# A change to a kernel

A Trainium2 kernel in raw Bass. Each change is traced through the code before it is run; then its result is given, and at the end why.

## The inputs

From the reference program:

~~~python
kernel_name = 'mk_cond_seq_d2_seqx_r4_5d80af'
~~~

The reference program's inputs, by name, type and shape:

~~~text
x: float32 [4, 512, 288]
cond_1152: float32 [4, 288]
L0_cond_w_mod: float32 [288, 1728]
L0_cond_b_mod: float32 [1728]
L0_cond_w_qkv: float32 [288, 864]
L0_cond_b_qkv: float32 [864]
L0_cond_g_q: float32 [18]
L0_cond_g_k: float32 [18]
L0_cond_w_proj: float32 [288, 288]
L0_cond_b_proj: float32 [288]
L0_cond_w1: float32 [288, 1152]
L0_cond_b1: float32 [1152]
L0_cond_w2: float32 [1152, 288]
L0_cond_b2: float32 [288]
L1_cond_w_adaln: float32 [288, 1728]
L1_cond_b_adaln: float32 [1728]
L1_cond_w_qkv: float32 [288, 864]
L1_cond_b_qkv: float32 [864]
L1_cond_w_proj: float32 [288, 288]
L1_cond_b_proj: float32 [288]
L1_cond_w_gate: float32 [288, 4]
L1_cond_w1: float32 [4, 288, 1152]
L1_cond_b1: float32 [4, 1152]
L1_cond_w2: float32 [4, 1152, 288]
L1_cond_b2: float32 [4, 288]
~~~

## The kernel

This version passes the check below. Parts that the changes do not touch are left out, as marked.

~~~python
from contextlib import ExitStack
import concourse.bass as bass
from concourse import mybir
F32 = mybir.dt.float32
F32R = mybir.dt.float32r
ALU = mybir.AluOpType
ACT = mybir.ActivationFunctionType
AX = mybir.AxisListType.X
P = 128
B = 4
NB = 512
TB = NB // P
T = B * TB
C = 288
CR = C - 2 * P
NH = 16
HD = C // NH
HG = 4
NG = NH // HG
GC = HG * HD
# ... lines 21 to 26 left out
M_ROW = 3 * HD
def f(ap):
    return ap.bitcast(F32)
PAIRS = [(0, 0), (1, 1), (0, 2), (1, 3), (2, 0), (3, 1), (4, 4)]
# ... lines 31 to 39 stand in the diff
        rounds = B - 2
        self.uses, self.start, n = {}, {}, 0
        for section, uses, times in (
                ("before", self.PREPARED, 1),
                ("first", [u for u in self.BODY if u not in self.OUTPUT], 1),
                ("loop", self.BODY, rounds),
                ("last", [u for u in self.BODY if u not in self.PREPARED], 1),
                ("after", self.OUTPUT, 1)):
            self.uses[section], self.start[section] = uses, n
            n += len(uses) * times
    def at(self, use, where):
        section, b = where
        n = self.start[section] + self.uses[section].index(use)
        turn = n // 2 + 1
        if section == "loop":
            turn = b * (len(self.BODY) // 2) + (turn - len(self.BODY) // 2)
        return n % 2, turn
ORDER = BankOrder()
# ... lines 58 to 64 left out
def setup(nc, sem, sb, pb, L, S, first):
# ... lines 66 to 68 left out
    with ctx:
# ... lines 70 to 168 left out
        def _(dve):
# ... lines 170 to 175 left out
            dve.tensor_copy(pick[:, :, :], S["ident"][0:B, 0:B].unsqueeze(2).to_broadcast([B, B, P])
# ... lines 177 to 193 left out
        def _(pe):
# ... lines 195 to 213 left out
            for v, part in enumerate((0, 1, 3, 4)):
                for k, rows in ((0, P), (1, P), (2, CR)):
                    at = 16 + (3 * v + k) * 4
                    pe.transpose(ps_small[0:rows, 0, at:at + 4],
# ... lines 218 to 228 left out
def attention(nc, sem, sb, pb, L, S):
    l = L["l"]
    head_norm = l == 0
    X, ident = S["X"], S["ident"]
    Wqkv, Wproj, modT, gates = S["Wqkv"], S["Wproj"], S["modT"], S["gates"]
    SCALE = float(HD) ** -0.5
    ctx = ExitStack()
    with ctx:
        def t(name, shape, dt=F32):
            return sb(ctx, f"{name}_a{l}", shape, dt)
# ... lines 239 to 248 left out
        XS = t("XS", [P, 5, NB], F32R)
        qk = t("qk", [P, 2, QKW])
# ... lines 251 to 257 stand in the diff
        QKN = t("QKN", [P, TB, 2 * NG, HD, HG])
        v_in = t("v_in", [P, TB, C])
        V = t("V", [P, TB, NH, HD + 1])
        src = t("src", [GC, 4, NB], F32R)
        zero_row = t("zero_row", [NH, P], F32R)
        STK = [t(f"STK{g}", [KS_ROWS, 2, HG, NB], F32R) for g in range(NG)]
        neg_max = t("neg_max", [P, HG * TB])
# ... lines 265 to 271 stand in the diff
        ps_ring = pb(ctx, f"ps_ring{l}", [P, 3, 512], F32)
        ps_out = pb(ctx, f"ps_out{l}", [P, 512], F32)
# ... lines 274 to 286 left out
        full = [s("full0"), s("full1")]
        free = [s("free0"), s("free1")]
# ... lines 289 to 291 left out
        cen_done = s("cen_done")
# ... lines 293 to 299 left out
        v_done = s("v_done")
# ... lines 301 to 308 left out
        ot_done = s("ot_done")
        rden_done = s("rden_done")
        o_hi = s("o_hi")
        y_gated = s("y_gated")
        x_done = s("x_done")
# ... lines 314 to 318 left out
        SCORES = HG * TB
# ... lines 320 to 324 left out
        def _(pe):
            def fill(use, where):
                k, n = ORDER.at(use, where)
                if not isinstance(n, int) or n > 1:
                    pe.wait_ge(free[k], n - 1)
                return ps_shared[:, k, :], full[k]
            def transposes(use, where, rows, tile):
                ps, filled = fill(use, where)
                for i in range(TB):
                    mm = pe.transpose(ps[0:rows, P * i:P * i + P], tile(i), ident[:, :])
                mm.then_inc(filled, 1)
            def x_transposes(where, nb, uses):
                pe.wait_ge(xn_done, nb * TB + TB)
                for c, (use, rows) in enumerate((("xA", P), ("xB", P), ("xC", CR))):
                    if use in uses:
                        transposes(use, where, rows, lambda i: xn[:, i, P * c:P * c + rows])
            def o_transposes(where):
                for c, (use, rows) in enumerate((("oA", P), ("oB", P), ("oC", CR))):
                    transposes(use, where, rows, lambda i: ON[:, i, P * c:P * c + rows])
            def qk_transposes(where, g):
                for s_, name in enumerate("qk"):
                    transposes(f"{name}{g}", where, GC,
                               lambda i: QKN[:, i, NG * s_ + g, :, :].rearrange("p d j -> p (d j)"))
            def out_transposes(where, b, g):
                pe.wait_ge(ot_done, b * NG + (g + 1))
                transposes(f"o{g}", where, P, lambda i: OT[:, P * i:P * i + P])
            def qkv(where, nb, i):
                if i == 0:
                    pe.wait_ge(xs_hi, nb * 4 + 4)
                    pe.wait_ge(xs_lo, nb * 2 + 2)
                    pe.wait_ge(xs_lo_rest, nb + 1)
                for h in range(2):
                    ps, filled = fill(f"qkv{i}{'ab'[h]}", where)
                    for n, (w, x) in enumerate(PAIRS):
                        r = rows_of(w)
                        mm = pe.matmul(ps[:, 0:HALF], XS[0:r, x, P * i:P * i + P],
# ... lines 361 to 371 stand in the diff
                        mm = pe.matmul(ps[:, 0:C], XS[0:r, x, P * i:P * i + P], Wproj[0:r, w, :],
                                       start=(n == 0), stop=(n == len(PAIRS) - 1))
                    mm.then_inc(filled, 1)
            def max_scores(g, j, i):
                pe.matmul(ps_max[:, (i * HG + j) % 2, :], STK[g][:, 0, j, P * i:P * i + P],
                          STK[g][:, 1, j, :], start=True, stop=True).then_inc(max_full, 1)
            def exp_scores(b, g, n):
                i, j = divmod(n, HG)
                if n >= 3:
                    pe.wait_ge(ring_done, events(b, g) + (n - 2))
                elif n == 1:
                    pe.wait_ge(ring_done, events(b, g))
                elif n == 0 and not (isinstance(b, int) and b == 0 and g == 0):
# ... lines 385 to 387 left out
            def max_rows(n_groups, before):
                pe.wait_ge(max_done, n_groups * SCORES)
                if before is not None:
                    pe.wait_ge(ring_done, before)
                pe.transpose(ps_ring[0:SCORES, SCORES % 3, 0:P], neg_max[:, :], ident[:, :]
                             ).then_inc(ring_full, 1)
            def values(b, g, i):
                for j in range(HG):
                    pe.wait_ge(ring_done, events(b, g) + (HG * i + j + 1))
                    mm = pe.matmul(ps_out[32 * j:32 * j + HD + 1, :], V[:, i, HG * g + j, :],
                                   probs[:, i % 2, j, :], start=(i == 0), stop=(i == TB - 1))
                mm.then_inc(pv_done, 1)
            def batch(section, b):
                where, nb = (section, b), b + 1
                prepares, projects = section != "last", section != "first"
                for g in range(NG):
                    ahead = (g + 1) % NG
                    has_ahead = g < NG - 1 or prepares
                    pe.wait_ge(m_loaded, b * (16 * NG) + (16 * g + 16))
                    for i in range(TB):
                        for j in range(HG):
                            n = HG * i + j
                            exp_scores(b, g, n)
                            if has_ahead:
                                if n == 0:
                                    pe.wait_ge(loaded[ahead],
                                               (nb if ahead == 0 else b) * LOADS + FIRST_LOADS)
# ... lines 415 to 449 stand in the diff
                qkv(before, 0, i)
            pe.wait_ge(qkn_done, TB)
            for g in range(NG - 1):
                qk_transposes(before, g)
            pe.wait_ge(inited, 2)
            pe.wait_ge(loaded[0], FIRST_LOADS)
            for i in range(TB):
                for j in range(HG):
                    if i * HG + j >= 2:
                        pe.wait_ge(max_done, i * HG + j - 1)
                    max_scores(0, j, i)
            max_rows(1, None)
            batch("first", 0)
            with pe.Fori(1, B - 1) as b:
                batch("loop", b)
            batch("last", B - 1)
# ... lines 466 to 472 stand in the diff
                if isinstance(nb, int) and nb <= 1:
                    act.wait_ge(coef_done, nb + 1)
                if isinstance(nb, int) and nb == 1:
                    k, n = ORDER.at("xC", ("before", None))
                    act.wait_ge(full[k], n)
                elif not isinstance(nb, int):
                    act.wait_ge(x_done, nb - 2)
                    act.sem_inc(parted, 1)
                for i in range(TB):
                    one = bass.ds(nb * TB + i, 1)
                    act.activation(xn[:, i:i + 1, :], X[:, one, :], ACT.Identity,
# ... lines 484 to 492 stand in the diff
                    act.activation(XS[:, c, :], xt[:, c, :], ACT.Copy).then_inc(xs_hi, 1)
                k, n = ORDER.at("xC", where)
                act.wait_ge(free[k], n)
                act.activation(XS[0:CR, 4, :], xt_rest[:, :], ACT.Copy).then_inc(xs_hi, 1)
                act.activation(XS[2 * CR:3 * CR, 4, :], xt_rest[:, :], ACT.Copy).then_inc(xs_hi, 1)
            def squares(nb, i):
                if head_norm:
                    if not (isinstance(nb, int) and nb == 0 and i == 0):
                        act.wait_ge(h_var_done, nb * TB + i)
                    act.wait_ge(cen_done, nb * TB + (i + 1))
                    act.activation(qk_sq[:, :], qk_cen[:, i % 2, :], ACT.Square).then_inc(sq_done, 1)
            def qk_hi(where, nb, g):
                first = isinstance(nb, int) and nb == 0
                if g >= 1:
                    act.wait_ge(loaded[g - 1], nb * LOADS + FIRST_LOADS)
                elif not first:
                    act.wait_ge(loaded[NG - 1], (nb - 1) * LOADS + FIRST_LOADS)
                for name in "qk":
                    k, n = ORDER.at(f"{name}{g}", where)
                    act.wait_ge(full[k], n)
# ... lines 513 to 520 left out
            def o_hi_parts(where):
                for c, (use, rows) in enumerate((("oA", P), ("oB", P), ("oC", CR))):
                    k, n = ORDER.at(use, where)
                    act.wait_ge(full[k], n)
                    if c < 2:
                        act.activation(XS[:, c, :], ps_shared[:, k, :], ACT.Copy).then_inc(o_hi, 1)
                    else:
                        for at in (0, 2 * CR):
                            act.activation(XS[at:at + CR, 4, :], ps_shared[0:CR, k, :], ACT.Copy
                                           ).then_inc(o_hi, 1)
            def batch(section, b):
                where, nb = (section, b), b + 1
                prepares, projects = section != "last", section != "first"
                if prepares:
                    normalise(nb)
                for g in range(NG):
                    for i in range(TB):
                        if i >= 2:
                            act.wait_ge(pv_done, b * (NG * TB) + (TB * g + i - 1))
                        for j in range(HG):
                            n = HG * i + j
# ... lines 542 to 563 stand in the diff
            normalise(0)
            x_hi(before)
            for i in range(TB):
                squares(0, i)
            for g in range(NG - 1):
                qk_hi(before, 0, g)
            max_rows(0, 0)
            batch("first", 0)
            with act.Fori(1, B - 1) as b:
                batch("loop", b)
            batch("last", B - 1)
            o_hi_parts(("after", None))
        @block.vector
        def _(dve):
            def coefficients(n, tiles):
                for i in tiles:
# ... lines 580 to 582 left out
                for i in tiles:
                    mv = dve.bn_aggr(mean_var[:, i, :], stats[:, i, :])
                mv.then_inc(mv_done, 1)
            def modulate(where, nb, uses):
                for c, use in enumerate(("xA", "xB", "xC")):
                    if use in uses:
                        k, n = ORDER.at(use, where)
                        dst = xt_rest[:, :] if c == 2 else xt[:, c, :]
                        rows = CR if c == 2 else P
                        dve.wait_ge(full[k], n)
                        dve.sem_inc(parted, 1)
                        dve.tensor_scalar(dst, ps_shared[0:rows, k, :],
                                          modT[0:rows, 1, c, bass.ds(nb, 1)],
                                          modT[0:rows, 0, c, bass.ds(nb, 1)],
                                          ALU.mult, ALU.add).then_inc(free[k], 1)
            def x_lo_rest(nb):
                dve.wait_ge(xs_hi, nb * 4 + 4)
                dve.tensor_tensor(XS[CR:2 * CR, 4, :], xt_rest[:, :], f(XS[0:CR, 4, :]),
                                  ALU.subtract).then_inc(xs_lo_rest, 1)
            def qkv(where, nb, i):
# ... lines 603 to 608 stand in the diff
                                      ALU.add).then_inc(free[ka], 1)
                else:
                    dve.tensor_tensor(
                        QKN[:, i, 0:cut, :, :].rearrange("p g d j -> p g j d"),
                        ps_shared[:, ka, 0:HALF].rearrange("p (g j d) -> p g j d", g=cut, j=HG),
                        bias[:, 0:HALF].rearrange("p (g j d) -> p g j d", g=cut, j=HG),
                        ALU.add).then_inc(free[ka], 1)
                dve.wait_ge(full[kb], nb_)
                rest = QKW - HALF
                if head_norm:
                    dve.tensor_tensor(qk[:, i % 2, HALF:QKW], ps_shared[:, kb, 0:rest],
                                      bias[:, HALF:QKW], ALU.add).then_inc(qk_done, 1)
                else:
                    dve.tensor_tensor(
                        QKN[:, i, cut:2 * NG, :, :].rearrange("p g d j -> p g j d"),
                        ps_shared[:, kb, 0:rest].rearrange("p (g j d) -> p g j d", g=2 * NG - cut, j=HG),
                        bias[:, HALF:QKW].rearrange("p (g j d) -> p g j d", g=2 * NG - cut, j=HG),
                        ALU.add).then_inc(qkn_done, 1)
                if where[0] != "before":
                    dve.wait_ge(v_done, nb)
                dve.tensor_tensor(v_in[:, i, :], ps_shared[:, kb, rest:HALF], bias[:, QKW:3 * C],
                                  ALU.add).then_inc(free[kb], 1)
                if head_norm:
                    n = nb * TB + (i + 1)
                    dve.wait_ge(qk_done, n)
# ... lines 634 to 642 stand in the diff
                if not isinstance(n, int) or n > 1:
                    dve.wait_ge(h_v_done, n - 1)
                dve.wait_ge(sq_done, n)
                dve.reduce_sum(h_var[:, :], qk_sq[:, :].rearrange("p (h d) -> p h d", d=HD),
                               AX).then_inc(h_var_done, 1)
            def head_gain(nb, i):
                dve.wait_ge(cen_scaled, nb * TB + (i + 1))
                for s_ in range(2):
                    gn = dve.tensor_tensor(
                        QKN[:, i, NG * s_:NG * s_ + NG, :, :].rearrange("p g d j -> p g j d"),
                        qk_cen[:, i % 2, C * s_:C * s_ + C].rearrange("p (g j d) -> p g j d", g=NG, j=HG),
                        S["gain"][:, s_, :].unsqueeze(1).unsqueeze(1).to_broadcast([P, NG, HG, HD]),
                        ALU.mult)
                gn.then_inc(qkn_done, 1)
            def qk_lo(where, nb, g):
                for s_, name in enumerate("qk"):
                    k, _ = ORDER.at(f"{name}{g}", where)
                    dve.wait_ge(hi_done, nb * (2 * NG) + (2 * g + s_ + 1))
                    dve.tensor_tensor(src[:, LO_OF[name], :], ps_shared[0:GC, k, :],
                                      f(src[:, HI_OF[name], :]), ALU.subtract).then_inc(free[k], 1)
            def maxima(n, done):
                dve.wait_ge(max_full, done + (n + 1))
                dve.reduce_max(neg_max[:, (n % HG) * TB + n // HG:(n % HG) * TB + n // HG + 1],
                               ps_max[:, n % 2, :], AX, negate=True).then_inc(max_done, 1)
# ... lines 667 to 681 stand in the diff
                    k, _ = ORDER.at(use, where)
                    dve.wait_ge(o_hi, ob * 4 + (c + 1))
                    dve.tensor_tensor(XS[:, 2 + c, :], ps_shared[:, k, :], f(XS[:, c, :]),
                                      ALU.subtract).then_inc(free[k], 1)
                k, _ = ORDER.at("oC", where)
# ... lines 687 to 694 stand in the diff
                                      ALU.add).then_inc(free[k], 1)
            def batch(section, b):
                where, nb = (section, b), b + 1
                prepares, projects = section != "last", section != "first"
                for g in range(NG):
                    for i in range(TB):
# ... lines 701 to 740 stand in the diff
            dve.memset(f(zero_row[:, :]), 0.0)
            dve.memset(f(STK[0][:, 0, :, :]), 0.0)
            dve.memset(f(STK[0][:, 1, :, :]), 1.0).then_inc(inited, 1)
            modulate(before, 0, ("xA", "xB", "xC"))
            x_lo_rest(0)
# ... lines 746 to 750 left out
            for i in range(TB):
                qkv(before, 0, i)
                if head_norm and i >= 1:
                    head_squares(0, i - 1)
                    head_gain(0, i - 1)
            if head_norm:
                head_squares(0, TB - 1)
                head_gain(0, TB - 1)
            for g in range(NG - 1):
                qk_lo(before, 0, g)
            for n in range(SCORES):
                maxima(n, 0)
            batch("first", 0)
            with dve.Fori(1, B - 1) as b:
                batch("loop", b)
# ... lines 766 to 772 stand in the diff
                pool.wait_ge(mv_done, n + 1)
                pool.tensor_scalar(var_eps[:, tiles, :], mean_var[:, tiles, 1:2], EPS, 1.0,
                                   ALU.add, ALU.mult)
                pool.tensor_scalar(neg_mean[:, tiles, :], mean_var[:, tiles, 0:1], -1.0, 1.0,
                                   ALU.mult, ALU.mult).then_inc(ve_done, 1)
                pool.wait_ge(ve_done, n + 1)
                pool.tensor_tensor(rstd[:, tiles, :], var_eps[:, tiles, :],
                                   S["neg_half"][:, tiles].unsqueeze(2), ALU.pow).then_inc(rstd_done, 1)
                pool.wait_ge(rstd_done, n + 1)
                pool.tensor_tensor(neg_mean_rstd[:, tiles, :], neg_mean[:, tiles, :], rstd[:, tiles, :],
                                   ALU.mult).then_inc(coef_done, 1)
# ... lines 784 to 788 left out
            def centre(where, nb, i):
                n = nb * TB + i
                pool.wait_ge(h_mean_done, n + 1)
                if where[0] != "before" or i >= 2:
                    pool.wait_ge(qkn_done, n - 1)
# ... lines 794 to 800 stand in the diff
                pool.wait_ge(h_var_done, n)
                pool.sem_inc(parted, 1)
                pool.tensor_scalar(h_v[:, :], h_var[:, :], 1.0 / HD, EPS, ALU.mult, ALU.add
# ... lines 804 to 808 left out
                pool.tensor_tensor(
                    qk_cen[:, i % 2, :].rearrange("p (h d) -> p h d", d=HD),
                    qk_cen[:, i % 2, :].rearrange("p (h d) -> p h d", d=HD),
                    h_rstd[:, :].unsqueeze(2).to_broadcast([P, 2 * NH, HD]),
                    ALU.mult).then_inc(cen_scaled, 1)
            def copy_v(where, nb):
                k, n = ORDER.at("qkv3b", where)
                pool.wait_ge(free[k], n)
                if where[0] != "before":
                    pool.wait_ge(pv_done, nb * (NG * TB))
                    pool.sem_inc(parted, 1)
                pool.tensor_scalar(V[:, :, :, 0:HD].rearrange("p i h d -> p (i h) d"),
                                   v_in[:, :, :].rearrange("p i (h d) -> p (i h) d", d=HD),
                                   1.0, 1.0, ALU.mult, ALU.mult).then_inc(v_done, 1)
            def add_output(where, ob):
                for i in range(TB):
                    k, n = ORDER.at(f"proj{i}", where)
                    pool.wait_ge(free[k], n)
                pool.sem_inc(parted, 1)
                gate = gates[:, 0, bass.ds(ob, 1), :]
                pool.tensor_tensor(y[:, :, :], y[:, :, :], gate.to_broadcast([P, TB, C]), ALU.mult
                                   ).then_inc(y_gated, 1)
                pool.wait_ge(y_gated, ob + 1)
                pool.sem_inc(parted, 1)
                x_batch = X[:, bass.ds(ob * TB, TB), :]
                pool.tensor_tensor(x_batch, x_batch, y[:, :, :], ALU.add).then_inc(x_done, 1)
            def batch(section, b):
# ... lines 836 to 852 stand in the diff
            coefficients(1, slice(TB, T))
            if head_norm:
                for i in range(TB):
                    centre(("before", None), 0, i)
                    scale_heads(0, i)
            pool.wait_ge(v_ones, 1)
            copy_v(("before", None), 0)
            batch("first", 0)
            with pool.Fori(1, B - 1) as b:
                batch("loop", b)
            batch("last", B - 1)
            add_output(("after", None), B - 1)
        @block.sync
        def _(sp):
            def stacks(where, g):
                for name in "qk":
                    k, n = ORDER.at(f"{name}{g}", where)
                    sp.wait_ge(free[k], n)
                    sp.sem_inc(parted, 1)
                for at, parts in enumerate(PARTS):
                    for s_, part in enumerate(parts):
                        sp.dma_start(f(STK[g][HD * at:HD * at + HD, s_, :, :]), f(src[:, part, :])
                                     ).then_inc(loaded[g], 16)
# ... lines 876 to 880 left out
            def batch(section, b):
                where = (section, b)
# ... lines 883 to 897 stand in the diff
                    sp.wait_ge(inited, 2)
                stacks(("before", None), g)
            max_row(0, 1)
            batch("first", 0)
            with sp.Fori(1, B - 1) as b:
                batch("loop", b)
            batch("last", B - 1)
def mlp(nc, sem, sb, pb, L, S):
# ... lines 906 to 908 left out
    with ctx:
        def t(name, shape, dt=F32):
            return sb(ctx, f"{name}_m{l}", shape, dt)
# ... lines 912 to 971 left out
        x_done = s("x_done")
# ... lines 973 to 975 left out
        NPIECES = 3 + len(RUNS)
        PIECE_DMAS = [1, 1, 3, 1, 1, 1]
        def arrived(e, n):
            slot = n % 2
            before = sum(PIECE_DMAS[m] for m in range(NPIECES) if m % 2 == slot) * e
            return slot, 16 * (before + sum(PIECE_DMAS[m] for m in range(n + 1) if m % 2 == slot))
        block = ctx.enter_context(nc.Block())
        @block.sync
        def _(sp):
            for e in range(E):
                w1, w2 = L["w1"][e], L["w2"][e]
                for n in range(NPIECES):
# ... lines 988 to 992 left out
                    elif n == 2:
# ... lines 994 to 1001 left out
            if L["out"] is not None:
                for b in range(B):
                    sp.wait_ge(x_done, ((E - 1) * B + b + 1) * TB)
# ... lines 1005 to 1030 left out
        def _(pool):
            def coefficients(nb):
# ... lines 1033 to 1035 left out
                pool.tensor_scalar(var_eps[:, :, :], mean_var[:, :, 1:2], EPS, 1.0, ALU.add, ALU.mult)
                pool.tensor_scalar(neg_mean[:, :, :], mean_var[:, :, 0:1], -1.0, 1.0, ALU.mult, ALU.mult
                                   ).then_inc(ve_done, 1)
                pool.wait_ge(ve_done, nb + 1)
                pool.tensor_tensor(rstd[:, :, :], var_eps[:, :, :],
                                   S["neg_half"][:, 0:TB].unsqueeze(2), ALU.pow).then_inc(rstd_done, 1)
                pool.wait_ge(rstd_done, nb + 1)
                pool.tensor_tensor(neg_mean_rstd[:, :, :], neg_mean[:, :, :], rstd[:, :, :],
                                   ALU.mult).then_inc(coef_done, 1)
# ... lines 1045 to 1054 left out
            for e in range(1, E):
                if e >= 2:
                    pool.wait_ge(y_full, (e - 1) * B * TB)
                for n in range(NPIECES):
                    split_piece(pool, e, n, lambda hi, src: pool.tensor_scalar(hi, src, 1.0, 1.0, ALU.mult, ALU.mult))
        @block.scalar
        def _(act):
# ... lines 1062 to 1068 left out
            def x_hi(b):
                cols = slice(NB * b, NB * b + NB)
                for c in range(2):
                    act.wait_ge(ln_free, LN_USES * b + c + 1)
                    act.activation(XS[:, c, cols], xt[:, c, :], ACT.Copy).then_inc(xs_hi, 1)
                act.wait_ge(ln_free, LN_USES * b + 3)
                act.activation(XS[0:CR, 4, cols], xt_rest[:, :], ACT.Copy).then_inc(xs_hi, 1)
                act.activation(XS[2 * CR:3 * CR, 4, cols], xt_rest[:, :], ACT.Copy).then_inc(xs_hi, 1)
# ... lines 1077 to 1088 left out
            x_hi(0)
            for b in range(B):
# ... lines 1091 to 1093 left out
                for c in range(NHC):
                    gelu(b, 0, c)
                    if c == 2 and b + 1 < B:
                        x_hi(b + 1)
# ... lines 1098 to 1102 left out
        def _(dve):
# ... lines 1104 to 1118 left out
            def modulated(b):
# ... lines 1120 to 1123 left out
                for c, rows in enumerate((P, P, CR)):
                    dst = xt_rest[:, :] if c == 2 else xt[:, c, :]
                    dve.wait_ge(ln_full, LN_USES * b + c + 1)
                    dve.tensor_scalar(dst, ps_ln[0:rows, :], modT[0:rows, 3, c, b:b + 1],
                                      modT[0:rows, 2, c, b:b + 1], ALU.mult, ALU.add
# ... lines 1129 to 1133 left out
            def route(b):
# ... lines 1135 to 1142 left out
                for e in range(4):
# ... lines 1144 to 1146 left out
                    step = dve.tensor_scalar(rank[:, :, e], beats[:, n, :], sign, start, ALU.mult, ALU.add)
# ... lines 1148 to 1154 left out
                dve.tensor_tensor(shifted[:, :, :], logits[:, :, :],
                                  best[:, :].unsqueeze(2).to_broadcast([P, TB, 4]), ALU.subtract
                                  ).then_inc(shifted_done, 1)
                dve.wait_ge(ex_done, b + 1)
                link(dve.scalar_tensor_tensor(out=picked[:, :, :], in0=rank[:, :, :], scalar=2.0,
                                              in1=ex[:, :, :], op0=ALU.is_lt, op1=ALU.mult))
# ... lines 1161 to 1180 left out
            def accumulate(i, e, b):
# ... lines 1182 to 1185 left out
                for k in range(TB):
                    dve.wait_ge(y_free, i * TB + (k + 1))
                    dve.sem_inc(parted, 1)
                    dve.tensor_tensor(y[:, k:k + 1, :], y[:, k:k + 1, :], gates[:, 1, bass.ds(b, 1), :],
                                      ALU.mult).then_inc(y_gated, 1)
                for k in range(TB):
# ... lines 1192 to 1194 left out
                    if E > 1:
                        dve.scalar_tensor_tensor(out=x_tile, in0=y[:, k:k + 1, :],
                                                 scalar=cw[:, bass.ds(b * TB + k, 1), e:e + 1],
                                                 in1=x_tile, op0=ALU.mult, op1=ALU.add
                                                 ).then_inc(x_done, 1)
                    else:
                        dve.tensor_tensor(x_tile, x_tile, y[:, k:k + 1, :], ALU.add).then_inc(x_done, 1)
# ... lines 1202 to 1223 left out
        def _(pe):
            def x_transposes(b):
                pe.wait_ge(xn_done, TB * b + TB)
                for c, rows in enumerate((P, P, CR)):
                    n = LN_USES * b + c
                    if n >= 1:
                        pe.wait_ge(ln_free, n)
                    for i in range(TB):
                        mm = pe.transpose(ps_ln[0:rows, P * i:P * i + P],
                                          xn[:, i, P * c:P * c + rows], ident[:, :])
                    mm.then_inc(ln_full, 1)
# ... lines 1235 to 1238 left out
            def route_logits(b):
                if E > 1:
                    pe.wait_ge(ln_free, LN_USES * b + 3)
                    for i in range(TB):
                        at = P * (TB * b + i)
# ... lines 1244 to 1370 left out
~~~

## The check

Each version is built for the chip and then run in the instruction-level simulator with its race detector on. The run must end, and the outputs must be finite and agree with the reference within bounds. A version can fail by a data race, a semaphore race, a deadlock, NaN or inf, wrong values, a read of memory that it has not written, or a refusal by the build. The simulator fills memory that was never written with NaN and refuses most reads of bytes that still belong to an earlier tile.

## Change 1, to the kernel above

~~~diff
--- before.py
+++ after.py
@@ -31,9 +31,9 @@
 def rows_of(plane):
     return 96 if plane == 4 else P
 class BankOrder:
-    BODY = (["q3", "k3", "xA", "xB", "xC", "oA", "oB", "oC", "proj0", "proj1", "proj2", "proj3"]
-            + ["qkv0a", "qkv0b", "o0", "qkv1a", "qkv1b", "qkv2a", "qkv2b", "o1", "qkv3a", "qkv3b"]
-            + ["q0", "k0", "o2", "q1", "k1", "q2", "k2", "o3"])
+    BODY = (["xA", "xB", "xC", "q3", "k3", "qkv0a", "qkv0b", "qkv1a", "qkv1b"]
+            + ["qkv2a", "qkv2b", "qkv3a", "qkv3b", "oA", "oB", "oC", "o0", "proj0", "proj1", "o1"]
+            + ["q0", "k0", "proj2", "proj3", "o2", "q1", "k1", "q2", "k2", "o3"])
     OUTPUT = ["oA", "oB", "oC", "proj0", "proj1", "proj2", "proj3"]
     PREPARED = [u for u in BODY if u[0] in "xqk" and u not in ("q3", "k3")]
     def __init__(self):
@@ -251,7 +251,7 @@
         qk_cen = t("qk_cen", [P, 2, QKW])
         qk_sq = t("qk_sq", [P, QKW])
         h_sum = t("h_sum", [P, 2 * NH])
-        h_mean = t("h_mean", [P, 2 * NH])
+        h_mean = t("h_mean", [P, TB, 2 * NH])
         h_var = t("h_var", [P, 2 * NH])
         h_v = t("h_v", [P, 2 * NH])
         h_rstd = t("h_rstd", [P, 2 * NH])
@@ -265,7 +265,7 @@
         neg_max_rows = t("neg_max_rows", [HG * TB, P], F32R)
         probs = t("probs", [P, 2, HG, NB])
         OT = t("OT", [P, NB])
-        rden = t("rden", [P, TB, HG])
+        rden = t("rden", [P, NG, TB, HG])
         ON = t("ON", [P, TB, C])
         ps_shared = pb(ctx, f"ps_shared{l}", [P, 2, 512], F32)
         ps_max = pb(ctx, f"ps_max{l}", [P, 2, 512], F32)
@@ -361,11 +361,11 @@
                                        Wqkv[0:r, w, HALF * h:HALF * h + HALF],
                                        start=(n == 0), stop=(n == len(PAIRS) - 1))
                     mm.then_inc(filled, 1)
-            def project(where):
+            def project(where, tiles):
                 for use in ("oA", "oB", "oC"):
                     k, n = ORDER.at(use, where)
                     pe.wait_ge(free[k], n)
-                for i in range(TB):
+                for i in tiles:
                     ps, filled = fill(f"proj{i}", where)
                     for n, (w, x) in enumerate(PAIRS):
                         r = rows_of(w)
@@ -415,35 +415,40 @@
                                 if n >= 2:
                                     pe.wait_ge(max_done, b * (NG * SCORES) + (SCORES * (g + 1) + n - 1))
                                 max_scores(ahead, j, i)
-                        if (g, i) == (0, 0):
+                        if prepares and (g, i) == (0, 0):
+                            x_transposes(where, nb, ("xA", "xB"))
+                        if prepares and (g, i) == (0, 1):
+                            x_transposes(where, nb, ("xC",))
+                        if (g, i) == (0, 2):
                             qk_transposes(where, NG - 1)
-                            if prepares:
-                                x_transposes(where, nb, ("xA", "xB"))
-                        if (g, i) == (0, 1):
-                            if prepares:
-                                x_transposes(where, nb, ("xC",))
-                            if projects:
-                                o_transposes(where)
-                            pe.wait_ge(v_done, b + 1)
-                        if (g, i) == (0, 2) and projects:
-                            project(where)
-                        if (g, i) == (2, 3) and prepares:
+                        if prepares and (g, i) in ((0, 3), (1, 0), (1, 1)):
+                            qkv(where, nb, {(0, 3): 0, (1, 0): 2, (1, 1): 3}[g, i])
+                        if projects and (g, i) == (1, 2):
+                            o_transposes(where)
+                        if (g, i) == (1, 3):
+                            out_transposes(where, b, 0)
+                        if prepares and (g, i) == (2, 2):
                             pe.wait_ge(qkn_done, nb * TB + TB)
                             qk_transposes(where, 0)
-                        if (g, i) == (3, 1) and prepares:
+                        if prepares and (g, i) == (3, 1):
                             qk_transposes(where, 1)
+                        if (g, i) == (0, 1):
+                            pe.wait_ge(v_done, b + 1)
                         if i >= 1:
                             values(b, g, i - 1)
                     if has_ahead:
                         max_rows(b * NG + (g + 2), events(b, g) + (SCORES - 2))
                     values(b, g, TB - 1)
-                    if g < 2 and prepares:
-                        qkv(where, nb, 2 * g)
-                    if g == NG - 1 and prepares:
-                        qk_transposes(where, 2)
-                    out_transposes(where, b, g)
-                    if g < 2 and prepares:
-                        qkv(where, nb, 2 * g + 1)
+                    if g == 0:
+                        if prepares:
+                            qkv(where, nb, 1)
+                        pe.wait_ge(ot_done, b * NG + 1)
+                    else:
+                        if projects and g < NG - 1:
+                            project(where, (2 * g - 2, 2 * g - 1))
+                        if prepares and g == NG - 1:
+                            qk_transposes(where, 2)
+                        out_transposes(where, b, g)
             before, after = ("before", None), ("after", None)
             x_transposes(before, 0, ("xA", "xB", "xC"))
             for i in range(TB):
@@ -466,7 +471,7 @@
             k, n = ORDER.at(f"o{NG - 1}", ("last", B - 1))
             pe.wait_ge(free[k], n)
             o_transposes(after)
-            project(after)
+            project(after, range(TB))
         @block.scalar
         def _(act):
             def normalise(nb):
@@ -484,9 +489,6 @@
                                    bias=neg_mean_rstd[:, one, :], scale=rstd[:, one, :]
                                    ).then_inc(xn_done, 1)
             def x_hi(where):
-                if where[0] == "loop":
-                    k, n = ORDER.at("proj3", where)
-                    act.wait_ge(full[k], n)
                 for c, use in enumerate(("xA", "xB")):
                     k, n = ORDER.at(use, where)
                     act.wait_ge(free[k], n)
@@ -542,22 +544,26 @@
                             act.wait_ge(ring_full, events(b, g) + (n + 1))
                             act.activation(probs[:, i % 2, j, :], ps_ring[:, n % 3, :], ACT.Exp,
                                            scale=SCALE).then_inc(ring_done, 1)
-                        if (g, i) == (0, 0):
+                        if prepares and (g, i) == (0, 1):
+                            x_hi(where)
+                        if (g, i) == (0, 2):
                             qk_hi(where, b, NG - 1)
-                        if (g, i) == (0, 1) and projects:
+                        if prepares and (g, i) == (1, 0):
+                            squares(nb, 1)
+                        if projects and (g, i) == (1, 2):
                             o_hi_parts(where)
-                        if (g, i) == (0, 3) and prepares:
-                            x_hi(where)
-                        if g in (1, 2) and i < 2 and prepares:
-                            squares(nb, 2 * (g - 1) + i)
-                        if (g, i) == (2, 3) and prepares:
+                        if prepares and (g, i) == (1, 3):
+                            squares(nb, 2)
+                        if prepares and (g, i) == (2, 2):
                             qk_hi(where, nb, 0)
-                        if (g, i) == (3, 1) and prepares:
+                        if prepares and (g, i) == (3, 1):
                             qk_hi(where, nb, 1)
                     if g < NG - 1 or prepares:
                         max_rows(events(b, g) + SCORES, b * NG + (g + 1))
                     act.wait_ge(pv_done, b * (NG * TB) + (TB * g + TB))
                     act.activation(OT[:, :], ps_out[:, :], ACT.Copy).then_inc(ot_done, 1)
+                    if g in (0, 1) and prepares:
+                        squares(nb, (0, 3)[g])
                     if g == NG - 1 and prepares:
                         qk_hi(where, nb, 2)
             before = ("before", None)
@@ -603,6 +609,8 @@
                 (ka, na), (kb, nb_) = (ORDER.at(f"qkv{i}{h}", where) for h in "ab")
                 cut = HALF // GC
                 bias = S["bqkv"]
+                if head_norm and (where[0] != "before" or i >= 2):
+                    dve.wait_ge(cen_done, nb * TB + (i - 1))
                 dve.wait_ge(full[ka], na)
                 if head_norm:
                     dve.tensor_tensor(qk[:, i % 2, 0:HALF], ps_shared[:, ka, 0:HALF], bias[:, 0:HALF],
@@ -634,9 +642,7 @@
                     dve.reduce_sum(h_sum[:, :], qk[:, i % 2, :].rearrange("p (h d) -> p h d", d=HD),
                                    AX).then_inc(h_sum_done, 1)
                     dve.wait_ge(h_sum_done, n)
-                    if where[0] != "before" or i > 0:
-                        dve.wait_ge(cen_done, n - 1)
-                    dve.tensor_scalar(h_mean[:, :], h_sum[:, :], 1.0 / HD, None, ALU.mult
+                    dve.tensor_scalar(h_mean[:, i, :], h_sum[:, :], 1.0 / HD, None, ALU.mult
                                       ).then_inc(h_mean_done, 1)
             def head_squares(nb, i):
                 n = nb * TB + (i + 1)
@@ -667,15 +673,12 @@
             def normalise_out(where, b, g):
                 k, n = ORDER.at(f"o{g}", where)
                 ps = ps_shared[:, k, :].rearrange("p (i j r) -> p i j r", i=TB, j=HG)
-                if (where[0], g) == ("last", NG - 1):
-                    before_k, before_n = ORDER.at(f"o{g - 1}", where)
-                    dve.wait_ge(free[before_k], before_n)
                 dve.wait_ge(full[k], n)
-                dve.reciprocal(rden[:, :, :].unsqueeze(3), ps[:, :, :, HD:HD + 1]).then_inc(rden_done, 1)
+                dve.reciprocal(rden[:, g, :, :].unsqueeze(3), ps[:, :, :, HD:HD + 1]).then_inc(rden_done, 1)
                 dve.wait_ge(rden_done, b * NG + (g + 1))
                 dve.tensor_tensor(ON[:, :, GC * g:GC * g + GC].rearrange("p i (j d) -> p i j d", j=HG),
                                   ps[:, :, :, 0:HD],
-                                  rden[:, :, :].unsqueeze(3).to_broadcast([P, TB, HG, HD]),
+                                  rden[:, g, :, :].unsqueeze(3).to_broadcast([P, TB, HG, HD]),
                                   ALU.mult).then_inc(free[k], 1)
             def o_lo_parts(where, ob):
                 for c, use in enumerate(("oA", "oB")):
@@ -687,8 +690,8 @@
                 dve.wait_ge(o_hi, ob * 4 + 4)
                 dve.tensor_tensor(XS[CR:2 * CR, 4, :], ps_shared[0:CR, k, :], f(XS[0:CR, 4, :]),
                                   ALU.subtract).then_inc(free[k], 1)
-            def projected(where):
-                for i in range(TB):
+            def projected(where, tiles):
+                for i in tiles:
                     k, n = ORDER.at(f"proj{i}", where)
                     dve.wait_ge(full[k], n)
                     dve.tensor_tensor(y[:, i, :], ps_shared[:, k, 0:C], S["bproj"][:, :],
@@ -701,40 +704,47 @@
                         if g < NG - 1 or prepares:
                             for j in range(HG):
                                 maxima(HG * i + j, b * (NG * SCORES) + SCORES * (g + 1))
-                        if (g, i) == (0, 0):
+                        if prepares and (g, i) == (0, 0):
+                            modulate(where, nb, ("xA", "xB"))
+                        if prepares and (g, i) == (0, 1):
+                            modulate(where, nb, ("xC",))
+                        if (g, i) == (0, 2):
+                            if prepares:
+                                x_lo_rest(nb)
                             qk_lo(where, b, NG - 1)
-                            if prepares:
-                                modulate(where, nb, ("xA", "xB"))
-                        if (g, i) == (0, 1):
-                            if prepares:
-                                modulate(where, nb, ("xC",))
-                            if projects:
-                                o_lo_parts(where, b - 1)
-                        if (g, i) == (0, 2) and projects:
-                            if section == "last":
-                                dve.wait_ge(x_done, B - 2)
-                            projected(where)
-                        if not prepares:
-                            continue
-                        if (g, i) == (0, 3):
-                            x_lo_rest(nb)
-                        if head_norm and g in (1, 2):
-                            if i < 2:
-                                head_squares(nb, 2 * (g - 1) + i)
-                            elif i == 2:
-                                head_gain(nb, 2 * (g - 1))
-                                head_gain(nb, 2 * (g - 1) + 1)
-                        if (g, i) == (2, 3):
+                        if prepares and (g, i) in ((0, 3), (1, 0), (1, 1)):
+                            qkv(where, nb, {(0, 3): 0, (1, 0): 2, (1, 1): 3}[g, i])
+                        if projects and (g, i) == (1, 2):
+                            o_lo_parts(where, b - 1)
+                        if (g, i) == (1, 3):
+                            normalise_out(where, b, 0)
+                        if prepares and head_norm:
+                            if (g, i) in ((1, 0), (1, 1)):
+                                head_squares(nb, i)
+                            if (g, i) == (1, 2):
+                                head_gain(nb, 0)
+                                head_gain(nb, 1)
+                            if (g, i) == (2, 0):
+                                head_squares(nb, 2)
+                                head_squares(nb, 3)
+                            if (g, i) == (2, 1):
+                                head_gain(nb, 2)
+                                head_gain(nb, 3)
+                        if prepares and (g, i) == (2, 2):
                             qk_lo(where, nb, 0)
-                        if (g, i) == (3, 1):
+                        if prepares and (g, i) == (3, 1):
                             qk_lo(where, nb, 1)
-                    if g < 2 and prepares:
-                        qkv(where, nb, 2 * g)
-                    if g == NG - 1 and prepares:
+                    if g == 0:
+                        if prepares:
+                            qkv(where, nb, 1)
+                        continue
+                    if projects and g < NG - 1:
+                        if section == "last" and g == 1:
+                            dve.wait_ge(x_done, B - 2)
+                        projected(where, (2 * g - 2, 2 * g - 1))
+                    if prepares and g == NG - 1:
                         qk_lo(where, nb, 2)
                     normalise_out(where, b, g)
-                    if g < 2 and prepares:
-                        qkv(where, nb, 2 * g + 1)
             before, after = ("before", None), ("after", None)
             coefficients(0, range(TB))
             dve.memset(ps_out[:, :], 0.0)
@@ -766,7 +776,7 @@
             batch("last", B - 1)
             o_lo_parts(after, B - 1)
             dve.wait_ge(x_done, B - 1)
-            projected(after)
+            projected(after, range(TB))
         @block.gpsimd
         def _(pool):
             def coefficients(n, tiles):
@@ -794,7 +804,7 @@
                 pool.tensor_tensor(
                     qk_cen[:, i % 2, :].rearrange("p (h d) -> p h d", d=HD),
                     qk[:, i % 2, :].rearrange("p (h d) -> p h d", d=HD),
-                    h_mean[:, :].unsqueeze(2).to_broadcast([P, 2 * NH, HD]),
+                    h_mean[:, i, :].unsqueeze(2).to_broadcast([P, 2 * NH, HD]),
                     ALU.subtract).then_inc(cen_done, 1)
             def scale_heads(nb, i):
                 n = nb * TB + (i + 1)
@@ -836,17 +846,15 @@
                 where, nb = (section, b), b + 1
                 if section != "last":
                     x_lo(nb)
-                if section != "first":
-                    add_output(where, b - 1)
-                if section == "last":
-                    return
-                if head_norm:
-                    for i in range(0, TB, 2):
+                    for i in range(0, TB if head_norm else 0, 2):
                         centre(where, nb, i)
                         centre(where, nb, i + 1)
                         scale_heads(nb, i)
                         scale_heads(nb, i + 1)
-                copy_v(where, nb)
+                if section != "first":
+                    add_output(where, b - 1)
+                if section != "last":
+                    copy_v(where, nb)
             pool.memset(V[:, :, :, :], 1.0).then_inc(v_ones, 1)
             coefficients(0, slice(0, TB))
             x_lo(0)
@@ -883,15 +891,15 @@
                 prepares = section != "last"
                 stacks(where, NG - 1)
                 for g in range(NG):
-                    if g == NG - 1 and prepares:
-                        stacks(where, 1)
+                    if g >= 2 and prepares:
+                        stacks(where, g - 2)
                     if g < NG - 1 or prepares:
                         max_row((g + 1) % NG, events(b, g) + EVENTS)
                     if prepares:
                         sp.dma_start(f(STK[g][M_ROW:M_ROW + 1, 0, :, :]), f(zero_row[:, :])
                                      ).then_inc(loaded[g], 16)
-                        if g >= 2:
-                            stacks(where, 0 if g == 2 else 2)
+                if prepares:
+                    stacks(where, 2)
             sp.wait_ge(inited, 1)
             for g in range(NG - 1):
                 if g == 1:
~~~

### Trace

1. The hunks in order:
   - `BODY` is reordered (30 uses over the two `ps_shared` banks; `PREPARED` derives from it).
   - `h_mean` becomes `[P, TB, 2*NH]`, and `rden` becomes `[P, NG, TB, HG]`.
   - `project(where, tiles)` now takes a tile list.
   - PE `batch` moves the x, q3/k3, qkv, o and proj uses. Group 0 ends with `pe.wait_ge(ot_done, b * NG + 1)`.
   - `project(after, range(TB))`.
   - `x_hi` loses its `full` wait on `proj3`.
   - ACT `batch` moves `x_hi`, `qk_hi`, `o_hi_parts` and `squares` (semaphores `sq_done`, `h_var_done`, `cen_done`).
   - DVE `qkv` gains a `cen_done` wait before writing `qk` and loses the later one; `h_mean[:, i, :]` is used.
   - `normalise_out` uses `rden[:, g]` and loses a `free` wait.
   - `projected(where, tiles)`.
   - DVE `batch` is rearranged.
   - Pool: `centre` reads `h_mean[:, i, :]`, and `add_output` moves after the centring.
   - SP: `stacks(0)` moves before `max_row(3)`, and `stacks(2)` moves to the end.

2. Bank order. The new indices are xA 0, xB 1, xC 2, q3 3, k3 4, qkv0a..qkv3b 5–12, oA 13, oB 14, oC 15, o0 16, proj0 17, proj1 18, o1 19, q0 20, k0 21, proj2 22, proj3 23, o2 24, q1 25, k1 26, q2 27, k2 28, o3 29. Counts are before 17, first 23, loop 30, last 13, so the starts are 17, 40, 100, 113. A round of 30 keeps bank parity and adds 15 turns. PE issues x at (0,0)/(0,1), q3/k3 at (0,2), qkv0 at (0,3), qkv1 after group 0, qkv2 at (1,0), qkv3 at (1,1), oA–oC at (1,2), o0 at (1,3), proj0/1 then o1, q0/k0 at (2,2), proj2/3 then o2, q1/k1 at (3,1), q2/k2, o3. DVE frees in the same order, so the counts agree.

3. `XS` after the removed `proj3` wait. Does `x_hi` of round b+1 overwrite `XS` under proj3? `act.wait_ge(free[k], n)` for xA needs DVE `modulate`, which waited on full xA, and PE issued that after proj3. The Trainium skill's TensorE page says matmuls complete in program order. Closed. `o_hi_parts` waits on full oA, which PE raises after qkv3. Closed.

4. `ON`. `normalise_out(where, b, 0)` at (1,3) follows `o_lo_parts`, whose `o_hi` waits imply that all three o transposes are complete. In `last`, PE reads `ON` at use 102. Its fill of k3 (use 101, bank 1, turn 51) already waited `free[1] >= 50`, which is o3 of use 99. Closed.

5. `ps_out` and `OT`. Does values(1,0) overwrite `ps_out` before ACT reads group 0? `pe.wait_ge(ot_done, b * NG + 1)` stands before it. `OT` for group 1 is written after `pv_done` of tile (1,3), and o0's transposes precede that on PE. Closed.

6. `qk`, `h_mean`, `rden`. Tile i writes `qk[:, i % 2]`, last read by `centre` of tile i-2, giving count nb*4+i-1. The new wait is exactly `nb * TB + (i - 1)`. For `h_mean[:, i]` the previous reader gave (nb-1)*4+i+1, which is below 4*nb+i-1. `rden[:, g]` is reused one round later, after many `full` waits that depend on `free`. Closed.

7. `y`. In loop round b, `qkv` waited `v_done >= b + 1`. That is the copy of round b-1, after its `add_output`. In `last`, `x_done >= 2` covers ob 0 and 1. Closed.

8. SP order. `stacks(0)` waits for q0/k0, freed by DVE at (2,2), and needs nothing from `max_row(3)`. STK[0]'s readers ended before `max_row(1, events(b, 0) + EVENTS)`. `stacks(1)` waits on DVE (3,1), before `max_row(0)`. `qk_hi(nb, 2)` waits on `loaded[1]`, issued earlier. No cycle arises here.

9. Head chain in `first` (b=0, nb=1; layer 0 has `head_norm` true). Base counts of `h_var_done`, `cen_done` and `sq_done` are 4.
   - squares(1,0) after group 0 waits `h_var_done >= 4` and `cen_done >= 5`. DVE qkv0 at (0,3) feeds `centre`. Met.
   - DVE (1,0): qkv2 waits `cen_done >= 5`, then head_squares 0 gives `h_var_done` 5.
   - ACT (1,0): squares 1 waits 5. Met.
   - DVE (1,1): head_squares 1 gives 6.
   - DVE (1,2): gains 0 and 1 raise `qkn_done` to 6, so centres 2 and 3 run on Pool, and `cen_done` reaches 8.
   - ACT (1,3): squares 2 waits `h_var_done >= 6` and `cen_done >= 7`. Met.

10. Next comes squares 3, placed by `if g in (0, 1) and prepares: squares(nb, (0, 3)[g])`, at the end of group 1. It executes `act.wait_ge(h_var_done, nb * TB + i)`, which is 4+3 = 7. Who raises it to 7? Only the third head_squares of the batch, head_squares(1,2), and the DVE diff puts that at `(g, i) == (2, 0)`. ACT therefore waits here before any exponential of group 2. Can DVE reach that call without ACT?

11. DVE group 2, i=0 first runs `for j in range(HG): maxima(HG * i + j, ...)`, j = 0..3. Maxima n=3 waits `max_full >= done + 4`, the fourth max_scores of this group. PE at (2,0) runs `exp_scores(b, g, n)` before `max_scores(ahead, j, i)`. At n=3 the printed branch is `if n >= 3: pe.wait_ge(ring_done, events(b, g) + (n - 2))`, i.e. events(0,2)+1.

12. Who produces events(0,2)+1? `values` waits `events(b, g) + (HG * i + j + 1)` for exponential n = HG*i+j, so +1 is ACT's exponential n=0 of group 2. In ACT program order it stands after squares 3. Could the `max_rows` event of group 1 supply it? That event belongs to the preceding count: PE's n=1 waits `events(b, g)` for the ring slots used before this group. It does not.

13. The cycle is: ACT at squares 3 needs head_squares 2 on DVE; DVE is in maxima n=3, before head_squares 2, and needs PE's fourth max_scores; PE is at exp_scores n=3 and needs ACT's exponential 0. Do the left-out lines 385–387 matter? They lie in the n==0 branch and the common issue; the n>=3 wait is printed. Could PE run ahead? The three ring banks allow only n = 0, 1, 2, so no.

14. Does anything fail earlier in `first`? PE (0,1) waits `v_done >= 1`, given by `copy_v` in the prologue. `x_lo_rest` at (0,2) waits for ACT's x_hi at (0,1), which waits for DVE's modulate of xC at (0,1). Projections are skipped in `first`. No race or unwritten read was found on this path. The growth of `h_mean` and `rden` is under 1 KiB per partition.

15. Weighing. The new bank order, `XS`, `ON`, `ps_out`, `qk` and DMA order all close. The wait for `h_var_done` 7 at the end of group 1 sits in a three-engine cycle independent of timing, met in the first batch of layer 0. The forecast is that the kernel hangs there.

Verdict before the run: it deadlocks (chance of passing: 4 in 100).

### Result

The version deadlocked.

~~~text
DeadlockException: Deadlock detected!
simulate(): machine quiescent with 41 timeline(s) still parked — deadlock:
  core 0 I-2481: parked on SemWait { wait: SyncWait { sync_type: semaphore, id: 137, ant_name: Some("h_var_done_a0"), wait_mode: sem_ge_imm, wait_value: Some(7), wait_reg: None }, receive_overhead_ns: 4 }
  core 0 I-3547: parked on SemWait { wait: SyncWait { sync_type: semaphore, id: 149, ant_name: Some("max_full_a0"), wait_mode: sem_ge_imm, wait_value: Some(52), wait_reg: None }, receive_overhead_ns: 7 }
  core 0 I-4377: parked on SemWait { wait: SyncWait { sync_type: semaphore, id: 137, ant_name: Some("h_var_done_a0"), wait_mode: sem_ge_imm, wait_value: Some(7), wait_reg: None }, receive_overhead_ns: 8 }
  core 0 I-4574: parked on SemWait { wait: SyncWait { sync_type: semaphore, id: 130, ant_name: Some("free0_a0"), wait_mode: sem_ge_imm, wait_value: Some(17), wait_reg: None }, receive_overhead_ns: 0 }
  core 0 I-674: parked on SemWait { wait: SyncWait { sync_type: semaphore, id: 153, ant_name: Some("ring_done_a0"), wait_mode: sem_ge_imm, wait_value: Some(36), wait_reg: None }, receive_overhead_ns: 29 }
[cut]
~~~

## Trying a fix

Steps 10 to 13 found this. ACT and Pool's scale_heads tile 2 park on h_var_done 7, DVE on max_full 52 (48+4), PE on ring_done 36. Tile 3's squares must follow ACT's first exponentials of group 2, so it moves to (2,0).

~~~diff
--- before.py
+++ after.py
@@ -555,4 +555,6 @@
                         if prepares and (g, i) == (1, 3):
                             squares(nb, 2)
+                        if prepares and (g, i) == (2, 0):
+                            squares(nb, 3)
                         if prepares and (g, i) == (2, 2):
                             qk_hi(where, nb, 0)
@@ -563,6 +565,6 @@
                     act.wait_ge(pv_done, b * (NG * TB) + (TB * g + TB))
                     act.activation(OT[:, :], ps_out[:, :], ACT.Copy).then_inc(ot_done, 1)
-                    if g in (0, 1) and prepares:
-                        squares(nb, (0, 3)[g])
+                    if g == 0 and prepares:
+                        squares(nb, 0)
                     if g == NG - 1 and prepares:
                         qk_hi(where, nb, 2)
~~~

ACT now runs exponentials 0 to 3 of group 2 first, so PE issues max_scores 3 and DVE reaches head_squares(nb, 2), raising the seventh count. Tile 3's squares then feeds head_squares(nb, 3) before (2,1). Tile order, counts and buffer sizes stay the same. The remaining risk is a later fault in the loop or last batch that this deadlock hid, especially in the new bank order; the printed waits there appear consistent. Chance of passing: 80 in 100.

The patched version passed the check.

The run confirms that the moved call breaks the cycle and that nothing later fails in this check; the patched version was not run on a chip. The patch cures the fault. It gives up tile 3's squares between groups 1 and 2. "Tile 3's squares must follow" is too strong: by the printed waits, `head_squares(nb, 2)` at the end of DVE's group 1 would also do, as its squares come at (1, 3).

## Why change 1 failed

The rule comes from the code: each engine meets its waits in program order, so a wait placed between two groups needs a producer that does not depend on the waiter's next group, directly or through a third engine.

Before the change, `squares(nb, 3)` stood at (2, 1), behind that group's first exponentials, so DVE could pass its `maxima` and reach `head_squares(nb, 2)`.

On a chip the same waits would hang (not run); the Trainium skill's page on hangs lists unsatisfiable semaphore waits as a cause.

The trace in hindsight. The forecast of the trace was right, and steps 10 to 13 decided it.

Step 1 lists `stacks(2)` as moved to the end; the call moves only in the text, since SP already issued it last in the batch. Step 13 set aside left-out lines, "the n==0 branch and the common issue", since the n ≥ 3 wait is printed. The result settles that nothing there breaks the cycle, and that the run reached group 2 of the `first` batch without an earlier reported fault. The closings for bank order, `XS`, `ON`, `ps_out`, `qk` and `y` fit the pass of the patched version, since its diff leaves those lines alone.

To carry over. When a software-pipelined kernel's stages are moved between engines' loops, take each moved wait and check that its producer stands, on its own engine, before the first work that needs, directly or through a third engine, anything the waiter runs after the wait. Ring depth, here three slots, limits how far the others can run ahead.
